# Tail of the last unit: convolution groups 2 and 3 split by sample half, the final mixes reordered over PSUM banks, and ScalarE and VectorE sharing each evacuation

A Trainium2 kernel in raw Bass, reviewed for correctness before it was run.

## The reference

~~~python
import numpy as np
import jax
import jax.numpy as jnp
def _softmax(x, axis=-1):
    return jax.nn.softmax(x, axis=axis)
def _gelu(x):
    return jax.nn.gelu(x, approximate=True)
def _silu(x):
    return jax.nn.silu(x)
def _sigmoid(x):
    return jax.nn.sigmoid(x)
def _layernorm(x, axis=-1, eps=1e-05):
    m = jnp.mean(x, axis=axis, keepdims=True)
    v = jnp.var(x, axis=axis, keepdims=True)
    return (x - m) / jnp.sqrt(v + eps)
def _scatter_add(tgt, idx, src, axis=0):
    return tgt.at[idx].add(src)
def _segment_sum(src, seg, n):
    return jax.ops.segment_sum(src, seg, n)
kernel_name = 'mk_cond_resid_d2_seqx_r4_3ade89'
def setup_inputs(seed: int=0):
    np.random.seed(seed)
    _w = jnp.asarray
    def _rec_inputs():
        import jax
        import jax.numpy as jnp
        _rk = jax.random.key(seed)
        x = -0.000125 + 0.9999 * jax.random.normal(jax.random.fold_in(_rk, 1), (128, 64, 1024), jnp.float32)
        _lenS = 64 - jax.random.randint(jax.random.fold_in(_rk, 7), (128,), 0, max(1, 64 // 4) + 1, jnp.int32)
        _lenS2 = 64 - jax.random.randint(jax.random.fold_in(_rk, 8), (128,), 0, max(1, 64 // 4) + 1, jnp.int32)
        cond_128 = 0.0061147 + 1.02565 * jax.random.normal(jax.random.fold_in(_rk, 11), (128, 128), jnp.float32)
        fside_S_0 = -0.022604 + 0.987366 * jax.random.normal(jax.random.fold_in(_rk, 12), (64,), jnp.float32)
        return (x, cond_128, fside_S_0)
    x, cond_128, fside_S_0 = _rec_inputs()
    def _L0_cond_setup():
        import jax, jax.numpy as jnp
        import numpy as np
        from jax import lax
        N, C_IN, L = (32, 64, 1024)
        C_OUT, K, GROUPS = (64, 9, 4)
        C_DIM, PAD, STRIDE = (128, 4, 1)
        key = jax.random.key(seed)
        k1, k2, k3, k4, k5 = jax.random.split(key, 5)
        x = jax.random.normal(k1, (N, C_IN, L), dtype=jnp.float32)
        c = jax.random.normal(k2, (N, C_DIM), dtype=jnp.float32)
        weight = jax.random.normal(k3, (C_OUT, C_IN // GROUPS, K), dtype=jnp.float32)
        c_weight = jax.random.normal(k4, (C_OUT, C_DIM), dtype=jnp.float32)
        bias = jax.random.normal(k5, (C_OUT,), dtype=jnp.float32)
        return {'x': x, 'c': c, 'weight': weight, 'c_weight': c_weight, 'bias': bias}
    _L0_cond_all = _L0_cond_setup()
    _L0_cond_in = {k: v for k, v in _L0_cond_all.items() if k in ('weight', 'c_weight')}
    del _L0_cond_all
    def _L1_cond_setup():
        import jax, jax.numpy as jnp
        import numpy as np
        K = 8
        T = 1.0
        D_EMBD = 128
        IN_C = 64
        OUT_C = 64
        BS = 32
        H = 1024
        HID = 128
        key = jax.random.key(seed)
        ks = jax.random.split(key, 10)
        s = lambda fan_in: 1.0 / np.sqrt(fan_in)
        return {'x': jax.random.normal(ks[0], (BS, IN_C, H), dtype=jnp.float32), 'embedding': jax.random.normal(ks[1], (BS, D_EMBD), dtype=jnp.float32), 'W0': jax.random.normal(ks[2], (D_EMBD, HID), dtype=jnp.float32) * s(D_EMBD), 'b0': jnp.zeros((HID,), dtype=jnp.float32), 'W1': jax.random.normal(ks[3], (HID, HID), dtype=jnp.float32) * s(HID), 'b1': jnp.zeros((HID,), dtype=jnp.float32), 'W2': jax.random.normal(ks[4], (HID, K), dtype=jnp.float32) * s(HID), 'b2': jnp.zeros((K,), dtype=jnp.float32), 'weight': jax.random.normal(ks[5], (K, OUT_C, IN_C, 1), dtype=jnp.float32) * s(IN_C), 'bias_k': jax.random.normal(ks[6], (K, OUT_C), dtype=jnp.float32) * 0.1}
    _L1_cond_all = _L1_cond_setup()
    _L1_cond_in = {k: v for k, v in _L1_cond_all.items() if k in ('W0', 'b0', 'W1', 'b1', 'W2', 'b2', 'weight', 'bias_k')}
    del _L1_cond_all
    return {'x': x, 'cond_128': cond_128, 'fside_S_0': fside_S_0, 'L0_cond_weight': _L0_cond_in['weight'], 'L0_cond_c_weight': _L0_cond_in['c_weight'], 'L1_cond_W0': _L1_cond_in['W0'], 'L1_cond_b0': _L1_cond_in['b0'], 'L1_cond_W1': _L1_cond_in['W1'], 'L1_cond_b1': _L1_cond_in['b1'], 'L1_cond_W2': _L1_cond_in['W2'], 'L1_cond_b2': _L1_cond_in['b2'], 'L1_cond_weight': _L1_cond_in['weight'], 'L1_cond_bias_k': _L1_cond_in['bias_k']}
def reference(x, cond_128, fside_S_0, L0_cond_weight, L0_cond_c_weight, L1_cond_W0, L1_cond_b0, L1_cond_W1, L1_cond_b1, L1_cond_W2, L1_cond_b2, L1_cond_weight, L1_cond_bias_k):
    import jax
    import jax.numpy as jnp
    def _L0_cond_ref(x, c, weight, c_weight, bias):
        import jax, jax.numpy as jnp
        import numpy as np
        from jax import lax
        N, C_IN, L = (32, 64, 1024)
        C_OUT, K, GROUPS = (64, 9, 4)
        C_DIM, PAD, STRIDE = (128, 4, 1)
        out = lax.conv_general_dilated(x, weight, window_strides=(STRIDE,), padding=[(PAD, PAD)], dimension_numbers=('NCH', 'OIH', 'NCH'), feature_group_count=GROUPS)
        ctx = jnp.einsum('nd,od->no', c, c_weight)
        out = out + ctx[:, :, None] + bias[None, :, None]
        return out
    def _L1_cond_ref(x, embedding, W0, b0, W1, b1, W2, b2, weight, bias_k):
        import jax, jax.numpy as jnp
        import numpy as np
        K = 8
        T = 1.0
        D_EMBD = 128
        IN_C = 64
        OUT_C = 64
        BS = 32
        H = 1024
        HID = 128
        h = jax.nn.gelu(embedding @ W0 + b0, approximate=False)
        h = jax.nn.gelu(h @ W1 + b1, approximate=False)
        att = jax.nn.softmax((h @ W2 + b2) / T, axis=-1)
        agg_w = jnp.einsum('bk,koi->boi', att, weight[..., 0])
        agg_b = att @ bias_k
        out = jnp.einsum('boi,bih->boh', agg_w, x) + agg_b[:, :, None]
        return out
    x = x + _L0_cond_ref(x, cond_128, L0_cond_weight, L0_cond_c_weight, fside_S_0)
    x = x + _L1_cond_ref(x, cond_128, L1_cond_W0, L1_cond_b0, L1_cond_W1, L1_cond_b1, L1_cond_W2, L1_cond_b2, L1_cond_weight, L1_cond_bias_k)
    return x
_drawn_inputs = setup_inputs
def setup_inputs(seed=0):
    import zlib
    import numpy as np
    out = dict(_drawn_inputs(seed))
    spreads = {'L1_cond_b0': (0.0, 0.607), 'L1_cond_b1': (0.0, 0.431), 'L1_cond_b2': (0.0, 0.337)}
    factors = {'L1_cond_bias_k': 28.039}
    for name, (base, spread) in spreads.items():
        noise = np.random.default_rng([zlib.crc32(name.encode()), seed]).standard_normal(out[name].shape)
        drawn = base * np.exp(spread * noise) if base else spread * noise
        out[name] = jnp.asarray(drawn.astype(out[name].dtype))
    for name, factor in factors.items():
        out[name] = (out[name] * factor).astype(out[name].dtype)
    return out
~~~

## The kernel before

This version passed the check below.

~~~python
from contextlib import ExitStack
import numpy as np
import concourse.bass as bass
from concourse import mybir
F32 = mybir.dt.float32
ALU = mybir.AluOpType
ACT = mybir.ActivationFunctionType
AX = mybir.AxisListType
P = 128
NS, C, L = 128, 64, 1024
G, TAPS, PAD = 4, 9, 4
CG = C // G
KQ = 2
CC = CG // KQ
PH = 4
NT = 3
S = 8
NU = NS // S
PR = S // 2
NP = NS // 2
H = L // 2
Q = H // 2
NJ = Q // PH
KE = 8
D = 128
XW = H + 2 * PAD
BANK = 512
RT = 4
RO = 4
CH = C // (RT * RO)
CK = 80
MLP_PARTS = {"condt": NS, "w0": D, "w1": D, "w2": KE, "b0": 1, "b1": 1, "fside": 1,
             "cw": C, "parity": 2, "pairs": NP, "turn": RO, "same": CG, "eye": P,
             "ones": P, "b2": KE}
MLP_COLS = sum(MLP_PARTS.values())
def build(nc, x, conv_w, mlp, const_w, mix_w, out):
    ctx = ExitStack()
    with ctx:
        def sb(name, shape, dt=F32):
            return ctx.enter_context(nc.sbuf_tensor(name, shape, dt))
        def ps(name, shape):
            return ctx.enter_context(nc.psum_tensor(name, shape, F32))
        def sem(name):
            return ctx.enter_context(nc.semaphore(name))
        xin = [sb(f"xin{i}", [P, CC, XW]) for i in range(2)]
        xph = [[sb(f"xph{i}{c}", [P, G, S // 2, NJ + 2, 2]) for c in range(2)] for i in range(2)]
        ycol = sb("ycol", [P, 2, S // 2, NJ // 16, PH, G, 8])
        ynat = [sb(f"ynat{i}", [P, S // 2, PH, 2, NJ, 2]) for i in range(2)]
        zout = sb("zout", [P, PR, L])
        mixt = sb("mixt", [P, C, NS])
        mixv = [sb(f"mixv{i}", [P, S, C]) for i in range(2)]
        wraw = sb("wraw", [P, NT * G + 1, C])
        wsum = wraw[:, 0:NT * G].rearrange("p (b g) c -> p b g c", b=NT)
        mlps = sb("mlps", [P, MLP_COLS])
        cut = dict(zip(MLP_PARTS, np.cumsum([0, *MLP_PARTS.values()])))
        condt, w0s, w1s, w2s, b0s, b1s, fsides, cws, parity, pairs, turn, same, eye, ones, b2s = (
            mlps[:, cut[n]:cut[n] + MLP_PARTS[n]] for n in MLP_PARTS)
        warm = sb("warm", [P, 1])
        negmax, esum, erec = sb("negmax", [P, 1]), sb("esum", [P, 1]), sb("erec", [P, 1])
        expv = sb("expv", [P, KE])
        att = sb("att", [P, RT * RO, KE])
        beta = sb("beta", [CK, NS])
        gsides = sb("gsides", [P, 2, C])
        gam = sb("gam", [P, NP])
        gamu = [sb(f"gamu{i}", [P, PR]) for i in range(2)]
        gprod = zout[:, 0, 0:KE * C].rearrange("p (e c) -> p e c", e=KE)
        attt = zout[:, 0, KE * C:].rearrange("p (o b) -> p o b", o=RO)
        mixw = zout[:, 1, 0:CH * P].rearrange("p (a c) -> p a c", a=CH)
        consts = zout[0:CK, 1, CH * P:]
        h1, h2 = zout[:, 2, 0:NS], zout[:, 2, NS:2 * NS]
        yps = ps("yps", [P, G * BANK])
        zps = ps("zps", [P, 4 * BANK])
        gps = zps[:, 2 * BANK:3 * BANK]
        sps = zps[:, 3 * BANK:4 * BANK]
        x_in = [sem(f"x_in{i}") for i in range(2)]
        x_first = sem("x_first")
        z_out = [sem(f"z_out{o}") for o in range(PR)]
        mlp_in, const_in, w_in, mix_in = (sem(n) for n in ("mlp_in", "const_in", "w_in", "mix_in"))
        zeroed = sem("zeroed")
        margins = sem("margins")
        turned = sem("turned")
        conv_begun, conv_done = sem("conv_begun"), sem("conv_done")
        ycol_made = sem("ycol_made")
        ynat_made = sem("ynat_made")
        mixv_made = sem("mixv_made")
        gam_mm = sem("gam_mm")
        gam_made = sem("gam_made")
        mix_begun, mix_done = sem("mix_begun"), sem("mix_done")
        z_made = sem("z_made")
        z_act, z_dve = sem("z_act"), sem("z_dve")
        last_mixes = sem("last_mixes")
        z_first = sem("z_first")
        w_sum = sem("w_sum")
        mm = sem("mm")
        act_mlp = sem("act_mlp")
        soft = sem("soft")
        beta_mm = sem("beta_mm")
        beta_made = sem("beta_made")
        const_eye = sem("const_eye")
        mix_eye = sem("mix_eye")
        const_mm = sem("const_mm")
        const_out = sem("const_out")
        const_sum = sem("const_sum")
        gam_cut = sem("gam_cut")
        agg_mm = sem("agg_mm")
        agg_out = sem("agg_out")
        def x_block(u, k, t, at, n):
            return x.rearrange("(u t s) (g k c) l -> u t k (s g) c l", t=2, s=S // 2, k=KQ, c=CC)[
                bass.ds(u, 1), t, k][:, :, :, at:at + n].rearrange("u q c l -> (u q) c l")
        def x_places(slot, i, k, t, at, n):
            first = C * i + 32 * k + t
            return xin[slot][first:C * i + 32 * k + 32:2][:, :, at - H * i + PAD:at - H * i + PAD + n]
        x_from, x_to = (0, H - PAD), (H + PAD, L)
        x_cut = [i * H + Q + PAD for i in range(2)]
        def x_piece(slot, u, i, k, t, part=None):
            at, to = ((x_from[i], x_to[i]) if part is None else
                      ((x_from[i], x_cut[i]), (x_cut[i], x_to[i]))[part])
            return x_places(slot, i, k, t, at, to - at), x_block(u, k, t, at, to - at)
        def z_rows(u, o):
            return out.rearrange("(b s) c l -> b (s c) l", s=2)[bass.ds(PR * u + o, 1)].rearrange("b p l -> (b p) l")
        def z_last(i, o):
            banks = (yps, zps)[i][:, 2 * BANK * (o // 2):2 * BANK * (o // 2) + 2 * BANK]
            return banks.rearrange("p (c i q j) -> p i c q j", c=2, i=2, q=PH)[:, o % 2]
        def out_last(i, o):
            return xin[0].rearrange("p c l -> p (c l)")[:, L * o + H * i:L * o + H * i + H]
        block = ctx.enter_context(nc.Block())
        @block.sync
        def _(sp):
            def load(u, slot):
                if not (isinstance(u, int) and u < 2):
                    sp.wait_ge(turned, 2 * u - 2)
                for i in range(2):
                    for t in range(2):
                        sp.dma_start(*x_piece(slot, u, i, 0, t)).then_inc(x_in[slot], 16)
            def store(u, o):
                sp.wait_ge(z_made, 8 * u + 2 * o + 2)
                sp.dma_start(z_rows(u, o), zout[:, o]).then_inc(z_out[o], 16)
            sp.dma_start(mlps[:], mlp).then_inc(mlp_in, 16)
            sp.dma_start(mixw, mix_w).then_inc(mix_in, 16)
            for k in range(KQ):
                for t in range(2):
                    sp.dma_start(*x_piece(0, 0, 0, k, t, 0)).then_inc(x_first, 16)
            for k in range(KQ):
                for t in range(2):
                    sp.dma_start(*x_piece(0, 0, 0, k, t, 1)).then_inc(x_in[0], 16)
            sp.dma_start(consts, const_w).then_inc(const_in, 16)
            load(1, 1)
            load(2, 0)
            load(3, 1)
            for u in range(2):
                store(u, 0)
                store(u, 1)
                load(u + 4, u % 2)
                store(u, 2)
                store(u, 3)
            with sp.Fori(3, NU // 2) as i:
                for c in range(2):
                    store(2 * i + c - 4, 0)
                    store(2 * i + c - 4, 1)
                    load(2 * i + c, c)
                    store(2 * i + c - 4, 2)
                    store(2 * i + c - 4, 3)
            for u in range(NU - 4, NU - 1):
                for o in range(PR):
                    store(u, o)
            for o in range(PR):
                sp.wait_ge(z_first, o + 1)
                sp.dma_start(z_rows(NU - 1, o)[:, 0:H], out_last(0, o)).then_inc(z_out[o], 16)
            for o in (0, 2, 1, 3):
                sp.wait_ge((z_act, z_dve)[o // 2], o % 2 + 1)
                sp.dma_start(z_rows(NU - 1, o)[:, H:L], out_last(1, o)).then_inc(z_out[o], 16)
            for o in range(PR):
                sp.wait_ge(z_out[o], 16 * NU + 16)
        @block.gpsimd
        def _(pool):
            def matrices(u, slot):
                if not (isinstance(u, int) and u < 2):
                    pool.wait_ge(z_made, 8 * u - 8)
                if isinstance(u, int) and u == 0:
                    pool.wait_ge(agg_out, 2 * CH)
                nc.gpsimd.tensor_copy(mixv[slot][:], mixt[:, :, bass.ds(S * u, S)].rearrange("p c b -> p b c")
                                      ).then_inc(mixv_made, 1)
                if isinstance(u, int) and u == 0:
                    pool.wait_ge(gam_made, 1)
                nc.gpsimd.tensor_copy(gamu[slot][:], gam[:, bass.ds(PR * u, PR)]).then_inc(gam_cut, 1)
            nc.gpsimd.memset(warm[:], 0.0).then_inc(zeroed, 1)
            pool.wait_ge(mlp_in, 16)
            pool.wait_ge(mix_in, 16)
            for a in range(CH):
                own = mixw[:, a].rearrange("p (d h g c) -> p d h g c", d=2, h=2, g=G)[:, :, :, a]
                nc.gpsimd.tensor_tensor(own, own, same.rearrange("p (h c) -> p h c", h=2).unsqueeze(1)
                                        .broadcast_to([P, 2, 2, 8]), ALU.add).then_inc(mix_eye, 1)
            pool.wait_ge(const_in, 16)
            experts = consts[0:C].rearrange("p (e c) -> p e c", e=KE)
            nc.gpsimd.tensor_tensor(experts, experts, eye[0:C, 0:C].unsqueeze(1).broadcast_to([C, KE, C]),
                                    ALU.add).then_inc(const_eye, 1)
            pool.wait_ge(const_out, 1)
            pool.wait_ge(soft, 2)
            nc.gpsimd.tensor_tensor(gprod, gprod, expv[:].unsqueeze(2).broadcast_to([P, KE, C]),
                                    ALU.mult).then_inc(const_sum, 1)
            for k, n in enumerate((4, 2, 1)):
                pool.wait_ge(const_sum, k + 1)
                nc.gpsimd.tensor_tensor(gprod[:, 0:n], gprod[:, 0:n], gprod[:, n:2 * n], ALU.add).then_inc(const_sum, 1)
            pool.wait_ge(const_sum, 4)
            for k in range(2):
                nc.gpsimd.tensor_scalar(gsides[:, k], gprod[:, 0], erec[:], parity[:, k:k + 1],
                                        ALU.mult, ALU.mult).then_inc(const_sum, 1)
            matrices(0, 0)
            matrices(1, 1)
            with pool.Fori(1, NU // 2) as i:
                for c in range(2):
                    matrices(2 * i + c, c)
        @block.scalar
        def _(act):
            def load(u, slot):
                if not (isinstance(u, int) and u < 2):
                    act.wait_ge(turned, 2 * u - 2)
                for i in range(2):
                    for t in range(2):
                        act.dma_start(*x_piece(slot, u, i, 1, t)).then_inc(x_in[slot], 16)
            def evacuate(u, slot, o):
                if o == 0:
                    act.wait_ge(gam_cut, u + 1)
                act.wait_ge(mix_done, 4 * u + o + 1)
                if not (isinstance(u, int) and u < 1):
                    act.wait_ge(z_out[o], 16 * u)
                for c in range(2):
                    at = 2 * BANK * (o % 2) + BANK * c
                    nc.scalar.activation(
                        zout[:, o].rearrange("p (i c j q) -> p c i j q", i=2, c=2, q=PH)[:, c],
                        zps[:, at:at + BANK].rearrange("p (q i j) -> p i j q", q=PH, i=2),
                        ACT.Identity, bias=gamu[slot][:, o:o + 1]).then_inc(z_made, 1)
            def evacuate_last(i, o, made):
                if i == 0 and o == 0:
                    act.wait_ge(gam_cut, NU)
                    act.wait_ge(turned, 2 * NU - 2)
                act.wait_ge(last_mixes, 4 * i + 2 * (o // 2) + 2)
                nc.scalar.activation(out_last(i, o).rearrange("p (c j q) -> p c j q", c=2, q=PH),
                                     z_last(i, o).rearrange("p c q j -> p c j q"),
                                     ACT.Identity, bias=gamu[1][:, o:o + 1]).then_inc(made, 1)
            def gather(a, i):
                act.wait_ge(agg_mm, 4 * a + 2 * i + 2)
                at = RT * RO * a + 2 * RO * i
                nc.scalar.activation(mixt[:, at:at + 2 * RO].rearrange("p c b -> p (c b)"),
                                     zps[:, 2 * BANK * i:2 * BANK * i + 2 * BANK], ACT.Copy).then_inc(agg_out, 1)
            act.dma_start(wraw[:], conv_w).then_inc(w_in, 16)
            for k in range(KQ):
                for t in range(2):
                    act.dma_start(*x_piece(0, 0, 1, k, t, 0)).then_inc(x_first, 16)
            act.wait_ge(zeroed, 1)
            nc.scalar.activation(warm[:], warm[:], ACT.Gelu)
            for t in range(2):
                act.dma_start(*x_piece(0, 0, 1, 0, t, 1)).then_inc(x_in[0], 16)
            act.wait_ge(mlp_in, 16)
            act.wait_ge(mm, 1)
            nc.scalar.activation(h1, sps[:, 0:NS], ACT.Gelu, bias=b0s).then_inc(act_mlp, 1)
            for t in range(2):
                act.dma_start(*x_piece(0, 0, 1, 1, t, 1)).then_inc(x_in[0], 16)
            act.wait_ge(mm, 2)
            nc.scalar.activation(h2, sps[:, NS:2 * NS], ACT.Gelu, bias=b1s).then_inc(act_mlp, 1)
            act.wait_ge(beta_mm, 1)
            nc.scalar.activation(beta[0:C], gps[0:C, 0:NS], ACT.Identity, bias=fsides[0:C]).then_inc(beta_made, 1)
            act.wait_ge(soft, 1)
            nc.scalar.activation(expv[:], sps[:, 2 * NS:2 * NS + KE], ACT.Exp, bias=negmax[:],
                                 accum_out=esum[:]).then_inc(act_mlp, 1)
            load(1, 1)
            for a in range(CH):
                gather(a, 0)
                gather(a, 1)
            load(2, 0)
            act.wait_ge(const_mm, 1)
            nc.scalar.activation(gprod.rearrange("p e c -> p (e c)"), gps, ACT.Copy).then_inc(const_out, 1)
            act.wait_ge(gam_mm, 1)
            nc.scalar.activation(gam[:], gps[:, 0:NP], ACT.Copy).then_inc(gam_made, 1)
            load(3, 1)
            for u in range(2):
                for o in range(PR):
                    evacuate(u, u, o)
                    if o == 1:
                        load(u + 4, u)
            with act.Fori(3, NU // 2) as i:
                for c in range(2):
                    for o in range(PR):
                        evacuate(2 * i + c - 4, c, o)
                        if o == 1:
                            load(2 * i + c, c)
            for u in range(NU - 4, NU - 1):
                for o in range(PR):
                    evacuate(u, u % 2, o)
            for o in range(PR):
                evacuate_last(0, o, z_first)
            for o in range(2):
                evacuate_last(1, o, z_act)
        @block.vector
        def _(dve):
            def phases(u, slot, c):
                if isinstance(u, int) and u == 0:
                    if c == 0:
                        dve.wait_ge(margins, 4)
                        dve.wait_ge(x_first, 128)
                    else:
                        dve.wait_ge(x_in[0], 128)
                else:
                    if c == 0:
                        dve.wait_ge(x_in[slot], 64 * u + 128 - 64 * slot)
                    if not (isinstance(u, int) and u < 2):
                        dve.wait_ge(conv_done, 4 * u - 4)
                nc.vector.transpose(
                    xph[slot][c][:].rearrange("q g s j t -> q j s g t"),
                    xin[slot][:, :, Q * c:Q * c + Q + 2 * PH].rearrange("q c (j p) -> q j c p", p=PH)).then_inc(turned, 1)
            def y_columns(u, g):
                dve.wait_ge(conv_done, 4 * u + g + 1)
                if g == 0 and not (isinstance(u, int) and u < 1):
                    dve.wait_ge(ynat_made, 2 * u)
                nc.vector.transpose(
                    ycol[:, :, :, :, :, g].rearrange("p i s j q c -> p i (s j) q c"),
                    yps[:, 2 * BANK * (g % 2):2 * BANK * (g % 2) + 2 * BANK]).then_inc(ycol_made, 1)
            def y_natural(u, slot, i):
                if i == 0:
                    dve.wait_ge(ycol_made, 4 * u + 4)
                    if not (isinstance(u, int) and u < 2):
                        dve.wait_ge(mix_done, 4 * u - 4)
                nc.vector.transpose(
                    ynat[slot][:, :, :, i].rearrange("p s q (j i) t -> p s j q (i t)", i=16),
                    ycol[:, i].rearrange("p s j q g c -> p (s j q g c)")).then_inc(ynat_made, 1)
            for i in range(2):
                nc.vector.memset(xin[i][0:C, :, 0:PAD], 0.0).then_inc(margins, 1)
                nc.vector.memset(xin[i][C:P, :, H + PAD:], 0.0).then_inc(margins, 1)
            nc.vector.memset(beta[C:CK], 1.0).then_inc(beta_made, 1)
            dve.wait_ge(w_in, 16)
            nc.vector.tensor_tensor(wsum[:, 1], wsum[:, 1], wraw[:, NT * G:].broadcast_to([P, G, C]),
                                    ALU.add).then_inc(w_sum, 1)
            dve.wait_ge(mm, 3)
            nc.vector.tensor_reduce(negmax[:], sps[:, 2 * NS:2 * NS + KE], AX.X, ALU.max, negate=True).then_inc(soft, 1)
            dve.wait_ge(act_mlp, 3)
            nc.vector.reciprocal(erec[:], esum[:]).then_inc(soft, 1)
            dve.wait_ge(soft, 2)
            nc.vector.tensor_scalar(att[:], expv[:].unsqueeze(1).broadcast_to([P, RT * RO, KE]),
                                    erec[:], None, ALU.mult).then_inc(soft, 1)
            dve.wait_ge(mm, 4)
            nc.vector.tensor_tensor(attt, sps[:, 0:NS].unsqueeze(1).broadcast_to([P, RO, NS]),
                                    turn.unsqueeze(2).broadcast_to([P, RO, NS]), ALU.mult).then_inc(soft, 1)
            phases(0, 0, 0)
            phases(0, 0, 1)
            y_columns(0, 0)
            y_columns(0, 1)
            phases(1, 1, 0)
            y_columns(0, 2)
            phases(1, 1, 1)
            y_columns(0, 3)
            y_natural(0, 0, 0)
            y_natural(0, 0, 1)
            def step(u, slot, more=True):
                for g in range(G):
                    y_columns(u, g)
                    if more and g < 2:
                        phases(u + 1, 1 - slot, g)
                for i in range(2):
                    y_natural(u, slot, i)
            for u in range(1, 3):
                step(u, u % 2)
            with dve.Fori(2, NU // 2) as i:
                for c in range(2):
                    step(2 * i - 1 + c, 1 - c)
            step(NU - 1, 1, more=False)
            dve.wait_ge(gam_cut, NU)
            for o in range(2, PR):
                dve.wait_ge(z_first, PR)
                dve.wait_ge(last_mixes, 8)
                nc.vector.tensor_scalar(out_last(1, o).rearrange("p (c j q) -> p c j q", c=2, q=PH),
                                        z_last(1, o).rearrange("p c q j -> p c j q"),
                                        gamu[1][:, o:o + 1], None, ALU.add).then_inc(z_dve, 1)
        @block.tensor
        def _(pe):
            def aggregate(a):
                for r in range(RT):
                    if a > 0 and r % 2 == 0:
                        pe.wait_ge(agg_out, 2 * a - 1 + r // 2)
                    nc.tensor.matmul(zps[:, BANK * r:BANK * r + BANK], mixw[32 * r:32 * r + 32, a],
                                     attt[32 * r:32 * r + 32].rearrange("p o b -> p (o b)"),
                                     start=True, stop=True).then_inc(agg_mm, 1)
            def conv(u, slot, g):
                if g == 0:
                    pe.wait_ge(turned, 2 * u + 2)
                if not (isinstance(u, int) and u < 1 and g < 2):
                    pe.wait_ge(ycol_made, 4 * u + g - 1)
                pe.sem_inc(conv_begun, 1)
                for b in range(NT):
                    for i in range(2):
                        rows = slice(C * i, C * i + C)
                        for c in range(2):
                            at = 2 * BANK * (g % 2) + BANK * i
                            last = nc.tensor.matmul(
                                yps[C * c:C * c + C, at:at + BANK].rearrange("p (s f) -> p s f", s=S // 2),
                                wsum[rows, b, g],
                                xph[slot][c][rows, g, :, b:b + NJ].rearrange("p s j t -> p s (j t)"),
                                start=b == 0, stop=b == NT - 1)
                last.then_inc(conv_done, 1)
            def mix(u, slot, o):
                if o == 0:
                    pe.wait_ge(ynat_made, 2 * u + 2)
                    pe.wait_ge(mixv_made, u + 1)
                if not (isinstance(u, int) and u < 1 and o < 2):
                    pe.wait_ge(z_made, 8 * u + 2 * o - 2)
                pe.sem_inc(mix_begun, 1)
                for c in range(2):
                    rows = slice(C * c, C * c + C)
                    at = 2 * BANK * (o % 2) + BANK * c
                    for s in range(2):
                        last = nc.tensor.matmul(
                            zps[C * s:C * s + C, at:at + BANK], mixv[slot][rows, 2 * o + s],
                            ynat[slot][rows, 2 * (o % 2) + s, :, :, :, o // 2].rearrange("p q i j -> p (q i j)"),
                            start=True, stop=True)
                last.then_inc(mix_done, 1)
            def mix_last(i, o):
                for c in range(2):
                    rows = slice(C * c, C * c + C)
                    for s in range(2):
                        last = nc.tensor.matmul(
                            z_last(i, o)[C * s:C * s + C, c], mixv[1][rows, 2 * o + s],
                            ynat[1][rows, 2 * (o % 2) + s, :, i, :, o // 2], start=True, stop=True)
                last.then_inc(last_mixes, 1)
            def step(u, slot):
                conv(u, slot, 0)
                conv(u, slot, 1)
                mix(u - 1, 1 - slot, 0)
                mix(u - 1, 1 - slot, 1)
                conv(u, slot, 2)
                conv(u, slot, 3)
                mix(u - 1, 1 - slot, 2)
                mix(u - 1, 1 - slot, 3)
            pe.wait_ge(mlp_in, 16)
            nc.tensor.matmul(sps[:, 0:NS], w0s, condt, start=True, stop=True).then_inc(mm, 1)
            nc.tensor.matmul(gps[0:C, 0:NS], cws, condt, start=True, stop=True).then_inc(beta_mm, 1)
            pe.wait_ge(act_mlp, 1)
            nc.tensor.matmul(sps[:, NS:2 * NS], w1s, h1, start=True, stop=True).then_inc(mm, 1)
            pe.wait_ge(act_mlp, 2)
            nc.tensor.matmul(sps[:, 2 * NS:2 * NS + KE], h2, w2s, start=True, stop=False)
            nc.tensor.matmul(sps[:, 2 * NS:2 * NS + KE], ones[0:1], b2s[0:1], start=False, stop=True).then_inc(mm, 1)
            pe.wait_ge(soft, 3)
            nc.tensor.matmul(sps[:, 0:NS], att[:].rearrange("p o e -> p (o e)"), eye,
                             start=True, stop=True).then_inc(mm, 1)
            pe.wait_ge(beta_made, 2)
            pe.wait_ge(soft, 4)
            pe.wait_ge(mix_eye, CH)
            aggregate(0)
            aggregate(1)
            aggregate(2)
            pe.wait_ge(w_sum, 1)
            conv(0, 0, 0)
            aggregate(3)
            conv(0, 0, 1)
            pe.wait_ge(agg_out, 2 * CH)
            pe.wait_ge(const_eye, 1)
            nc.tensor.matmul(gps, beta[:], consts, start=True, stop=True).then_inc(const_mm, 1)
            conv(0, 0, 2)
            conv(0, 0, 3)
            conv(1, 1, 0)
            pe.wait_ge(const_out, 1)
            pe.wait_ge(const_sum, 6)
            nc.tensor.matmul(gps[:, 0:NP], gsides[:].rearrange("p s c -> p (s c)"), pairs,
                             start=True, stop=True).then_inc(gam_mm, 1)
            conv(1, 1, 1)
            mix(0, 0, 0)
            pe.wait_ge(gam_made, 1)
            mix(0, 0, 1)
            conv(1, 1, 2)
            conv(1, 1, 3)
            mix(0, 0, 2)
            mix(0, 0, 3)
            step(2, 0)
            with pe.Fori(2, NU // 2) as i:
                for c in range(2):
                    step(2 * i - 1 + c, 1 - c)
            u = NU - 1
            for g in range(G):
                conv(u, 1, g)
            for o in range(PR):
                mix(u - 1, 0, o)
            pe.wait_ge(mixv_made, NU)
            pe.wait_ge(ycol_made, 4 * NU)
            for i in range(2):
                pe.wait_ge(ynat_made, 2 * NU - 1 + i)
                for o in range(PR):
                    if i == 1 and o % 2 == 0:
                        pe.wait_ge(z_made, 8 * u - 2 + o)
                    mix_last(i, o)
_p = np.arange(P)
K_CH = _p // 8 % 4 * CG + _p // 32 % 2 * 8 + _p % 8
def constants():
    c_in, phase_in = _p // PH % CG, _p % PH
    m = np.arange(C)
    c_out, phase_out = m // 32 * 8 + m % 8, m // 8 % PH
    residual = (c_in[:, None] == c_out) & (phase_in[:, None] == phase_out)
    parity = np.arange(NS)[:, None] % 2 == np.arange(2)
    pairs = np.arange(NS)[:, None] // 2 == np.arange(NP)
    turn = _p[:, None] // KE % RO == np.arange(RO)
    same = _p[:, None] // KE == np.arange(CG)
    return residual.astype(np.float32)[:, None], parity, pairs, turn, same
def conv_places(w):
    w = w.reshape(G, 2, 8, CG, TAPS).transpose(3, 0, 1, 2, 4)
    at = np.zeros((2, CG, PH, NT, G, 2, PH, 8), w.dtype)
    for b in range(NT):
        for p in range(PH):
            for q in range(PH):
                if 0 <= PH * b + p - q < TAPS:
                    at[:, :, p, b, :, :, q, :] = w[..., PH * b + p - q]
    return at.reshape(P, NT * G, C)
def kernel(**inputs):
    import concourse.bacc as bacc
    from concourse.bass_utils import run_bass_kernel_spmd
    a = {n: np.asarray(v) for n, v in inputs.items()}
    residual, parity, pairs, turn, same = constants()
    mix_w = a["L1_cond_weight"].reshape(KE, CH, RT, RO, C).transpose(2, 3, 0, 1, 4).reshape(P, CH, C)[:, :, K_CH]
    const_w = np.zeros((CK, KE * C), np.float32)
    const_w[:C] = a["L1_cond_weight"].reshape(KE * C, C).T
    const_w[C] = a["L1_cond_bias_k"].reshape(-1)
    mlp = np.zeros((P, MLP_COLS), np.float32)
    at = 0
    for name, v in {
            "condt": a["cond_128"].T, "w0": a["L1_cond_W0"], "w1": a["L1_cond_W1"], "w2": a["L1_cond_W2"],
            "b0": a["L1_cond_b0"][:, None], "b1": a["L1_cond_b1"][:, None], "fside": a["fside_S_0"][:, None],
            "cw": a["L0_cond_c_weight"].T, "parity": parity, "pairs": pairs, "turn": turn, "same": same,
            "eye": np.eye(P), "ones": np.ones((1, P)), "b2": a["L1_cond_b2"][None]}.items():
        mlp[:len(v), at:at + MLP_PARTS[name]] = v
        at += MLP_PARTS[name]
    arrays = {
        "x": a["x"], "conv_w": np.concatenate([conv_places(a["L0_cond_weight"]), residual], 1), "mlp": mlp,
        "const_w": const_w, "mix_w": mix_w,
    }
    arrays = {f"in_{n}": np.ascontiguousarray(v) for n, v in arrays.items()}
    nc = bacc.Bacc("TRN2", target_bir_lowering=False, num_devices=1)
    args = [nc.dram_tensor(n, v.shape, mybir.dt.from_np(v.dtype), kind="ExternalInput").ap() for n, v in arrays.items()]
    args.append(nc.dram_tensor("out", (NS, C, L), F32, kind="ExternalOutput").ap())
    build(nc, *args)
    r = run_bass_kernel_spmd(nc, [arrays], core_ids=[0])
    return r.results[0]["out"]
~~~

## The change

The change shortens the drain of unit 15, where no later work hides latency. Groups 2 and 3 of its convolution run in two sample halves (`conv_last(sh, g)`), so VectorE can build half of `ynat[1]` and TensorE can start mixes 0 and 2 while the second half is finished. Mix outputs alternate between `yps` and `zps`. ScalarE evacuates column half 0 of each pair and VectorE half 1, and each pair leaves in one full-row DMA from `xin[0]`.

~~~diff
--- before.py
+++ after.py
@@ -87,10 +87,10 @@
         gam_made = sem("gam_made")
         mix_begun, mix_done = sem("mix_begun"), sem("mix_done")
         z_made = sem("z_made")
         z_act, z_dve = sem("z_act"), sem("z_dve")
-        last_mixes = sem("last_mixes")
-        z_first = sem("z_first")
+        last_conv, last_cols, last_nat, last_mixes = (
+            sem(n) for n in ("last_conv", "last_cols", "last_nat", "last_mixes"))
         w_sum = sem("w_sum")
         mm = sem("mm")
         act_mlp = sem("act_mlp")
         soft = sem("soft")
@@ -117,13 +117,17 @@
                       ((x_from[i], x_cut[i]), (x_cut[i], x_to[i]))[part])
             return x_places(slot, i, k, t, at, to - at), x_block(u, k, t, at, to - at)
         def z_rows(u, o):
             return out.rearrange("(b s) c l -> b (s c) l", s=2)[bass.ds(PR * u + o, 1)].rearrange("b p l -> (b p) l")
-        def z_last(i, o):
-            banks = (yps, zps)[i][:, 2 * BANK * (o // 2):2 * BANK * (o // 2) + 2 * BANK]
-            return banks.rearrange("p (c i q j) -> p i c q j", c=2, i=2, q=PH)[:, o % 2]
-        def out_last(i, o):
-            return xin[0].rearrange("p c l -> p (c l)")[:, L * o + H * i:L * o + H * i + H]
+        last_pairs = (0, 2, 1, 3)
+        def y_last(g):
+            return yps[:, 2 * BANK * (g % 2):2 * BANK * (g % 2) + 2 * BANK].rearrange(
+                "p (i h f) -> p h i f", i=2, h=2)[:, 0]
+        def z_last(o):
+            return (yps, zps)[o % 2][:, 2 * BANK * (o // 2):2 * BANK * (o // 2) + 2 * BANK].rearrange(
+                "p (c f) -> p c f", c=2)
+        def out_last(o):
+            return xin[0].rearrange("p c l -> p (c l)")[:, L * o:L * o + L]
         block = ctx.enter_context(nc.Block())
         @block.sync
         def _(sp):
             def load(u, slot):
@@ -162,16 +166,14 @@
                     store(2 * i + c - 4, 3)
             for u in range(NU - 4, NU - 1):
                 for o in range(PR):
                     store(u, o)
+            for n, o in enumerate(last_pairs):
+                sp.wait_ge(z_act, n + 1)
+                sp.wait_ge(z_dve, n + 1)
+                sp.dma_start(z_rows(NU - 1, o), out_last(o)).then_inc(z_out[o], 16)
             for o in range(PR):
-                sp.wait_ge(z_first, o + 1)
-                sp.dma_start(z_rows(NU - 1, o)[:, 0:H], out_last(0, o)).then_inc(z_out[o], 16)
-            for o in (0, 2, 1, 3):
-                sp.wait_ge((z_act, z_dve)[o // 2], o % 2 + 1)
-                sp.dma_start(z_rows(NU - 1, o)[:, H:L], out_last(1, o)).then_inc(z_out[o], 16)
-            for o in range(PR):
-                sp.wait_ge(z_out[o], 16 * NU + 16)
+                sp.wait_ge(z_out[o], 16 * NU)
         @block.gpsimd
         def _(pool):
             def matrices(u, slot):
                 if not (isinstance(u, int) and u < 2):
@@ -229,16 +231,8 @@
                     nc.scalar.activation(
                         zout[:, o].rearrange("p (i c j q) -> p c i j q", i=2, c=2, q=PH)[:, c],
                         zps[:, at:at + BANK].rearrange("p (q i j) -> p i j q", q=PH, i=2),
                         ACT.Identity, bias=gamu[slot][:, o:o + 1]).then_inc(z_made, 1)
-            def evacuate_last(i, o, made):
-                if i == 0 and o == 0:
-                    act.wait_ge(gam_cut, NU)
-                    act.wait_ge(turned, 2 * NU - 2)
-                act.wait_ge(last_mixes, 4 * i + 2 * (o // 2) + 2)
-                nc.scalar.activation(out_last(i, o).rearrange("p (c j q) -> p c j q", c=2, q=PH),
-                                     z_last(i, o).rearrange("p c q j -> p c j q"),
-                                     ACT.Identity, bias=gamu[1][:, o:o + 1]).then_inc(made, 1)
             def gather(a, i):
                 act.wait_ge(agg_mm, 4 * a + 2 * i + 2)
                 at = RT * RO * a + 2 * RO * i
                 nc.scalar.activation(mixt[:, at:at + 2 * RO].rearrange("p c b -> p (c b)"),
@@ -286,12 +280,16 @@
                             load(2 * i + c, c)
             for u in range(NU - 4, NU - 1):
                 for o in range(PR):
                     evacuate(u, u % 2, o)
-            for o in range(PR):
-                evacuate_last(0, o, z_first)
-            for o in range(2):
-                evacuate_last(1, o, z_act)
+            act.wait_ge(gam_cut, NU)
+            act.wait_ge(turned, 2 * NU - 2)
+            for n, o in enumerate(last_pairs):
+                act.wait_ge(last_mixes, n + 1)
+                nc.scalar.activation(
+                    out_last(o).rearrange("p (i c j q) -> p c i j q", i=2, c=2, q=PH)[:, 0],
+                    z_last(o)[:, 0].rearrange("p (q i j) -> p i j q", q=PH, i=2),
+                    ACT.Identity, bias=gamu[1][:, o:o + 1]).then_inc(z_act, 1)
         @block.vector
         def _(dve):
             def phases(u, slot, c):
                 if isinstance(u, int) and u == 0:
@@ -361,16 +359,30 @@
                 step(u, u % 2)
             with dve.Fori(2, NU // 2) as i:
                 for c in range(2):
                     step(2 * i - 1 + c, 1 - c)
-            step(NU - 1, 1, more=False)
+            y_columns(NU - 1, 0)
+            y_columns(NU - 1, 1)
+            dve.wait_ge(ycol_made, 4 * NU - 2)
+            for sh in range(2):
+                for g in (2, 3):
+                    dve.wait_ge(last_conv, 2 * sh + g - 1)
+                    nc.vector.transpose(
+                        ycol[:, :, 2 * sh:2 * sh + 2, :, :, g].rearrange("p i s j q c -> p i (s j) q c"),
+                        y_last(g)).then_inc(last_cols, 1)
+                dve.wait_ge(last_cols, 2 * sh + 2)
+                dve.wait_ge(mix_done, 4 * NU - 8)
+                for i in range(2):
+                    nc.vector.transpose(
+                        ynat[1][:, 2 * sh:2 * sh + 2, :, i].rearrange("p s q (j i) t -> p s j q (i t)", i=16),
+                        ycol[:, i, 2 * sh:2 * sh + 2].rearrange("p s j q g c -> p (s j q g c)")).then_inc(last_nat, 1)
             dve.wait_ge(gam_cut, NU)
-            for o in range(2, PR):
-                dve.wait_ge(z_first, PR)
-                dve.wait_ge(last_mixes, 8)
-                nc.vector.tensor_scalar(out_last(1, o).rearrange("p (c j q) -> p c j q", c=2, q=PH),
-                                        z_last(1, o).rearrange("p c q j -> p c j q"),
-                                        gamu[1][:, o:o + 1], None, ALU.add).then_inc(z_dve, 1)
+            for n, o in enumerate(last_pairs):
+                dve.wait_ge(last_mixes, n + 1)
+                nc.vector.tensor_scalar(
+                    out_last(o).rearrange("p (i c j q) -> p c i j q", i=2, c=2, q=PH)[:, 1],
+                    z_last(o)[:, 1].rearrange("p (q i j) -> p i j q", q=PH, i=2),
+                    gamu[1][:, o:o + 1], None, ALU.add).then_inc(z_dve, 1)
         @block.tensor
         def _(pe):
             def aggregate(a):
                 for r in range(RT):
@@ -411,15 +423,31 @@
                             zps[C * s:C * s + C, at:at + BANK], mixv[slot][rows, 2 * o + s],
                             ynat[slot][rows, 2 * (o % 2) + s, :, :, :, o // 2].rearrange("p q i j -> p (q i j)"),
                             start=True, stop=True)
                 last.then_inc(mix_done, 1)
-            def mix_last(i, o):
+            def conv_last(sh, g):
+                if sh == 0:
+                    pe.wait_ge(ycol_made, 4 * NU - 5 + g)
+                else:
+                    pe.wait_ge(last_cols, g - 1)
+                for b in range(NT):
+                    for i in range(2):
+                        rows = slice(C * i, C * i + C)
+                        for c in range(2):
+                            last = nc.tensor.matmul(
+                                y_last(g)[C * c:C * c + C, i].rearrange("p (s f) -> p s f", s=2),
+                                wsum[rows, b, g],
+                                xph[1][c][rows, g, 2 * sh:2 * sh + 2, b:b + NJ].rearrange("p s j t -> p s (j t)"),
+                                start=b == 0, stop=b == NT - 1)
+                last.then_inc(last_conv, 1)
+            def mix_last(o):
                 for c in range(2):
                     rows = slice(C * c, C * c + C)
                     for s in range(2):
                         last = nc.tensor.matmul(
-                            z_last(i, o)[C * s:C * s + C, c], mixv[1][rows, 2 * o + s],
-                            ynat[1][rows, 2 * (o % 2) + s, :, i, :, o // 2], start=True, stop=True)
+                            z_last(o)[C * s:C * s + C, c], mixv[1][rows, 2 * o + s],
+                            ynat[1][rows, 2 * (o % 2) + s, :, :, :, o // 2].rearrange("p q i j -> p (q i j)"),
+                            start=True, stop=True)
                 last.then_inc(last_mixes, 1)
             def step(u, slot):
                 conv(u, slot, 0)
                 conv(u, slot, 1)
@@ -471,21 +499,22 @@
             step(2, 0)
             with pe.Fori(2, NU // 2) as i:
                 for c in range(2):
                     step(2 * i - 1 + c, 1 - c)
-            u = NU - 1
-            for g in range(G):
-                conv(u, 1, g)
+            conv(NU - 1, 1, 0)
+            conv(NU - 1, 1, 1)
+            for sh in range(2):
+                conv_last(sh, 2)
+                conv_last(sh, 3)
             for o in range(PR):
-                mix(u - 1, 0, o)
+                mix(NU - 2, 0, o)
             pe.wait_ge(mixv_made, NU)
-            pe.wait_ge(ycol_made, 4 * NU)
-            for i in range(2):
-                pe.wait_ge(ynat_made, 2 * NU - 1 + i)
-                for o in range(PR):
-                    if i == 1 and o % 2 == 0:
-                        pe.wait_ge(z_made, 8 * u - 2 + o)
-                    mix_last(i, o)
+            pe.wait_ge(last_cols, 4)
+            for o in last_pairs:
+                pe.wait_ge(last_nat, 2 * (o % 2) + 2)
+                if o % 2 == 1:
+                    pe.wait_ge(z_made, 8 * NU - 10 + 2 * (o // 2))
+                mix_last(o)
 _p = np.arange(P)
 K_CH = _p // 8 % 4 * CG + _p // 32 % 2 * 8 + _p % 8
 def constants():
     c_in, phase_in = _p // PH % CG, _p % PH
~~~

## The check

The check is the build for the chip, then a run in the instruction-level simulator with its race detector on. The run must end, and the outputs must be finite and agree with the reference within bounds. The ways it can end:

A. it passes
B. a data race: two accesses to the same memory (SBUF, PSUM or DRAM) that nothing orders, a PSUM bank conflict among them
C. a semaphore race: a wait that different increments can meet, or an increment or clear that is not ordered with a wait and can change what the wait sees
D. deadlock or hang: instructions wait on each other for ever, whether the build finds the cycle, the simulator stops, or the run times out
E. NaN or inf turns up in an output or on the way
F. wrong values: finite, but they differ from the reference by more than the check allows
G. a read of memory that was never written or still holds another tile's data, or an access out of bounds
H. the build refuses the kernel: no space, an operand or instruction that the hardware rules do not allow, or a check of the builder such as low-precision accumulation
I. the chip stops the program with an error

## The review, before the run

The numbers below use NU=16, u=15 and BANK=512.

**`yps` during the split convolution.**
- `conv_last(0, g)` waits for `ycol_made` at `4 * NU - 5 + g`, which is 61 and 62. These are the completions of `y_columns(15, 0)` and `y_columns(15, 1)` on the same bank pairs.
- `conv_last(1, g)` waits for `last_cols` at 1 and 2, the half-0 transposes of those banks.
- VectorE waits for `last_conv` at `2 * sh + g - 1`, which is 1, 2, 3, 4. TensorE issues in that same order.
- `y_last` always uses the first 256 columns of each bank, so the half-1 reuse is deliberate and is covered by those waits.
- `start=b == 0` opens one group per bank and partition half, as in `conv`.

**`ycol` and `ynat[1]`.**
- Total `ycol_made` is 60+2=62, matching `dve.wait_ge(ycol_made, 4 * NU - 2)`.
- Earlier `ycol` readers are covered by the `ynat_made` ≥ 30 wait in `y_columns(15, 0)`.
- `last_cols` ≥ `2 * sh + 2` precedes each natural transpose.
- `mix_done` ≥ 56 means mix(13), the previous reader of `ynat[1]`, has finished. TensorE issued it before conv(15).
- Half 1 writes sample slots 2 and 3 while TensorE may be reading slots 0 and 1; these are disjoint.

**Shapes.**
- `y_last(g)` is [P,2,256], streamed as (i, s2, j4, 32). The output is [P,2,8,4,8] in the same order.
- The (s j) merge is legal, because j has step 128 and count 4 and s has step 512.
- The natural output keeps four free dims, as before.
- The convolution matmul output is [64,2,128] against a [64,2,128] moving operand.

**Final mixes.**
- Pairs 0 and 2 go to `yps` banks 0–1 and 2–3 after `pe.wait_ge(last_cols, 4)`. Pairs 1 and 3 go to `zps`.
- `z_made` ≥ `8 * NU - 10 + 2 * (o // 2)` gives 118 for pair 1 and 120 for pair 3. After unit 14 the counts are 114, 116, 118, 120. Mix(14,2) used `zps` banks 0–1 and is evacuated at 118; mix(14,3) used banks 2–3 and is evacuated at 120.
- `last_nat` ≥ 2 or 4 matches slot `2 * (o % 2) + s`.
- Gating on `mixv_made` ≥ 16 is unchanged.

**Evacuation.**
- ScalarE reads bank c=0 and VectorE bank c=1. By the Trainium skill's "PSUM — Partial Sum Buffer", two engines collide only within one bank and quadrant, so parallel reading is safe.
- The (q i j)→(i j q) view equals the one in `evacuate`.
- `gamu[1]` is guarded by `gam_cut` ≥ 16 on both engines.

**`xin[0]` as staging (least trusted).**
- The extent is 4·1024=4096 of 4160 columns.
- ScalarE waits for `turned` ≥ 30, the end of phases(14). VectorE gets the same order transitively through `conv_done`.
- ScalarE writes columns 0–255 and 512–767 of a pair while VectorE writes 256–511 and 768–1023, with no order between them. The bytes are disjoint, but the bounding ranges interleave.
- The passing version already had unordered interleaved writes of this kind: the margin memsets of `xin` against the first x loads. A detector that compared only ranges would have refused those.

**Output DMA.**
- SP waits for both `z_act` and `z_dve` at n+1, in the same `last_pairs` order in which both engines produce.
- `z_out[o]` receives 15 stores plus one, 16·16=256, matching `16 * NU`. The removal of the extra +16 is consistent with one DMA replacing two.

**Deadlock.** VectorE's split transposes need only conv(15) and mix(13). Mix(14) follows `conv_last` on TensorE and needs ScalarE, SP and GpSimd, and none of these waits on the tail. Pool's matrices(15) needs `z_made` ≥ 112, which is unit 13. No use of `z_first`, `evacuate_last` or `ynat_made` above 30 remains.

**Numerics.** Every sum has the same terms in the same order, and each evacuation adds the same bias. Nothing unwritten is read.

Chances: A 0.90, B 0.04, C 0.01, D 0.01, E 0.005, F 0.015, G 0.005, H 0.01, I 0.005.
Forecast: A.

## The result

The version passed the check. It also gave the right result on a Trainium2 chip.

## An earlier try

An earlier version of this change failed with a data race:

~~~text
PsumBankConflict: PSUM bank conflict (core 0): DVE READ(yps) and the earlier PE WRITE(yps) both use PSUM bank 0, partitions 0-31, and nothing orders them: the earlier instruction is PE instruction #1001 and engine DVE is only synchronized with PE instructions through #980. Two engines may not access one 2048-byte PSUM bank within the same 32-partition quadrant at the same time, reads included and whether or not their bytes overlap (here partitions 0-63 on PE and 0-127 on DVE): the bank is one single-ported RAM per partition and the hardware does not arbitrate. On trn2 the NEFF runs to completion and NRT reports TRAINIUM_NC_ERROR_TYPE_PSUM_COLLISION (NRT_EXEC_COMPLETED_WITH_ERR, code 1004), a colliding read can return corrupted data and a colliding Activation or DVE write is mostly dropped; measured for every pairing of a PE write, an Activation read or write and a DVE read or write in one block, clean across quadrants and across banks. Order the two with a semaphore wait, or put them on different banks. (neuron-cc's scheduler fences such pairs, in a pass concourse does not run; Tile serializes the accesses to each PSUM bank.)
[cut]
~~~

From that version to this one:

~~~diff
--- before.py
+++ after.py
@@ -119,9 +119,9 @@
         def z_rows(u, o):
             return out.rearrange("(b s) c l -> b (s c) l", s=2)[bass.ds(PR * u + o, 1)].rearrange("b p l -> (b p) l")
         last_pairs = (0, 2, 1, 3)
-        def y_last(sh, g):
+        def y_last(g):
             return yps[:, 2 * BANK * (g % 2):2 * BANK * (g % 2) + 2 * BANK].rearrange(
-                "p (i h f) -> p h i f", i=2, h=2)[:, g // 2]
+                "p (i h f) -> p h i f", i=2, h=2)[:, 0]
         def z_last(o):
             return (yps, zps)[o % 2][:, 2 * BANK * (o // 2):2 * BANK * (o // 2) + 2 * BANK].rearrange(
                 "p (c f) -> p c f", c=2)
@@ -360,14 +360,16 @@
             with dve.Fori(2, NU // 2) as i:
                 for c in range(2):
                     step(2 * i - 1 + c, 1 - c)
-            dve.wait_ge(ynat_made, 2 * NU - 2)
+            y_columns(NU - 1, 0)
+            y_columns(NU - 1, 1)
+            dve.wait_ge(ycol_made, 4 * NU - 2)
             for sh in range(2):
-                for g in range(G):
-                    dve.wait_ge(last_conv, G * sh + g + 1)
+                for g in (2, 3):
+                    dve.wait_ge(last_conv, 2 * sh + g - 1)
                     nc.vector.transpose(
                         ycol[:, :, 2 * sh:2 * sh + 2, :, :, g].rearrange("p i s j q c -> p i (s j) q c"),
-                        y_last(sh, g)).then_inc(last_cols, 1)
-                dve.wait_ge(last_cols, G * sh + G)
+                        y_last(g)).then_inc(last_cols, 1)
+                dve.wait_ge(last_cols, 2 * sh + 2)
                 dve.wait_ge(mix_done, 4 * NU - 8)
                 for i in range(2):
                     nc.vector.transpose(
@@ -423,16 +425,16 @@
                             start=True, stop=True)
                 last.then_inc(mix_done, 1)
             def conv_last(sh, g):
-                if sh == 0 and g < 2:
+                if sh == 0:
                     pe.wait_ge(ycol_made, 4 * NU - 5 + g)
-                if sh == 1:
-                    pe.wait_ge(last_cols, g + 1)
+                else:
+                    pe.wait_ge(last_cols, g - 1)
                 for b in range(NT):
                     for i in range(2):
                         rows = slice(C * i, C * i + C)
                         for c in range(2):
                             last = nc.tensor.matmul(
-                                y_last(sh, g)[C * c:C * c + C, i].rearrange("p (s f) -> p s f", s=2),
+                                y_last(g)[C * c:C * c + C, i].rearrange("p (s f) -> p s f", s=2),
                                 wsum[rows, b, g],
                                 xph[1][c][rows, g, 2 * sh:2 * sh + 2, b:b + NJ].rearrange("p s j t -> p s (j t)"),
                                 start=b == 0, stop=b == NT - 1)
@@ -498,18 +500,19 @@
             with pe.Fori(2, NU // 2) as i:
                 for c in range(2):
                     step(2 * i - 1 + c, 1 - c)
-            pe.wait_ge(turned, 2 * NU)
+            conv(NU - 1, 1, 0)
+            conv(NU - 1, 1, 1)
             for sh in range(2):
-                for g in range(G):
-                    conv_last(sh, g)
+                conv_last(sh, 2)
+                conv_last(sh, 3)
             for o in range(PR):
                 mix(NU - 2, 0, o)
             pe.wait_ge(mixv_made, NU)
-            pe.wait_ge(last_cols, 2 * G)
+            pe.wait_ge(last_cols, 4)
             for o in last_pairs:
                 pe.wait_ge(last_nat, 2 * (o % 2) + 2)
                 if o % 2 == 1:
-                    pe.wait_ge(z_made, 8 * NU - 12 + 2 * (o // 2))
+                    pe.wait_ge(z_made, 8 * NU - 10 + 2 * (o // 2))
                 mix_last(o)
 _p = np.arange(P)
 K_CH = _p // 8 % 4 * CG + _p // 32 % 2 * 8 + _p % 8
~~~

## Why

The riskiest place is `yps`, where TensorE writes one group while VectorE transposes another out. The earlier try shows that distinct columns are not enough there. Its `y_last(sh, g)` chose the bank pair by `g % 2` and the column half by `g // 2`, so groups 0 and 2 shared banks 0 and 1. `conv_last(0, 2)` had no wait, because only `if sh == 0 and g < 2:` and `if sh == 1:` guarded it.

VectorE read group 0 once `last_conv` reached 1, while TensorE went on through group 1 into group 2. The message names this pair: a DVE read and a PE write in bank 0, "whether or not their bytes overlap".

The instruction numbers agree. Each `conv_last` issues 12 matmuls. If only matmuls take a number, 968 of them come before the tail (136 up to unit 0's mixes, then 13 steps of 64), so #980 ends `conv_last(0, 0)` and group 2 starts at #993. Then #1001 is its ninth matmul, with b=2, i=0 and c=0, which is bank 0 and partitions 0-63, as reported.

The passing version orders every reuse of a bank pair after the read of its previous occupant:
- `pe.wait_ge(ycol_made, 4 * NU - 5 + g)` is 61 for group 2 and 62 for group 3. These are the completed `y_columns(15, 0)` and `y_columns(15, 1)`.
- `pe.wait_ge(last_cols, g - 1)` is 1 and 2 for the second half, after the half-0 transposes of the same banks.
- `dve.wait_ge(last_conv, 2 * sh + g - 1)` is 1, 2, 3, 4 in TensorE's issue order.

While VectorE reads a convolution group from one bank pair, any TensorE write to `yps` can only be in the other. Lowering either PE wait by one would let a write meet the read of the previous occupant of that pair's banks (not run).

The final mixes reuse both buffers. Pairs 0 and 2 enter `yps` after `pe.wait_ge(last_cols, 4)`, when VectorE has finished all its reads of the convolution there. Pairs 1 and 3 enter `zps`. Unit 14's evacuations bring `z_made` to 114, 116, 118 and 120, and `mix(14, 2)` and `mix(14, 3)` are the last users of the two bank pairs. The wait `8 * NU - 10 + 2 * (o // 2)` gives 118 and 120, which is what is needed.

The earlier try had `8 * NU - 12`, giving 116 and 118. That would have allowed pair 1 to overwrite `mix(14, 2)` before ScalarE had drained it. No run shown reports that hazard by itself.

ScalarE reads `z_last(o)[:, 0]` and VectorE reads `z_last(o)[:, 1]`, which are two different banks. The Trainium skill's "PSUM — Partial Sum Buffer" says that even two reads collide within one bank and quadrant. Splitting by columns inside each bank would have been the earlier fault again (not run).

`ynat[1]` is rewritten after `dve.wait_ge(mix_done, 4 * NU - 8)`, which is 56 and so after unit 13's mixes. TensorE's `last_nat` waits of 2 and 4 match sample slots `2 * (o % 2) + s`. VectorE may write slots 2 and 3 while TensorE reads 0 and 1.

In `xin[0]` the two evacuating engines write disjoint columns that interleave. The pass shows that the detector accepts this. SP waits for both `z_act` and `z_dve` at n+1 before sending a pair. Each `z_out[o]` ends at 16 · 16 = 256, the new final wait.

The evidence does not settle whether the `z_made` slip alone would have been caught, since the bank conflict came first and the message is cut. It also does not show whether the tail became faster.

## On a chip

The version gave the right result on a Trainium2 chip, so correctness on hardware is supported by that statement. One right run does not by itself prove that no PSUM collision is possible, because a collision needs accesses to overlap in time; the Trainium skill's page on PSUM describes wrong reads near the edge of that overlap. Nothing shown gives the time on the chip.

## The review in hindsight

The forecast of A was right. Two steps mattered most, and they concern places where the earlier try differed. One placed 61 and 62 against `y_columns(15, 0)` and `y_columns(15, 1)` "on the same bank pairs". The other found that mix(14,2) "is evacuated at 118", so that pair 1's wait of 118 is enough. The same arithmetic on the earlier try gives no wait for `conv_last(0, 2)`, and a `z_made` wait of 116 where 118 is needed.

The ranking can be questioned. The review named `xin[0]` staging as least trusted because the bounding ranges interleave, although its bytes are disjoint and its own comparison with the margin memsets already made a refusal unlikely. The earlier try failed in `yps`: there the review checked the waits by bank and says the reuse of the first 256 columns "is covered by those waits", but does not say that a write to the other 256 columns during the read would still have been a conflict.

## What to carry to other kernels

When a PSUM tile is cut into smaller pieces so that engines overlap, check the order per bank and 32-partition quadrant, not per column: a write to the unused half of a bank can still collide with another engine's read of the other half. For each first write into a bank, find the last reader of that bank on each other engine and check that the wait covers that reader's completion, counting through the unit before the tail. When two engines share an evacuation, divide it by bank.
